# A change to a kernel

A Trainium2 kernel in raw Bass. Each change is traced through the code before it is run; then its result is given, and at the end why.

## The inputs

From the reference program:

~~~python
kernel_name = 'mk_gnn_resnorm_d1_gnn_r8_608c05'
~~~

The reference program's inputs, by name, type and shape:

~~~text
x: float32 [6250, 256]
src: int32 [200000]
dst: int32 [200000]
L0_gnn_W_gc: float32 [256, 256]
L0_gnn_b_gc: float32 [256]
L0_gnn_W_res: float32 [256, 256]
L0_gnn_b_res: float32 [256]
L0_gnn_Wg: float32 [256, 64]
L0_gnn_bg: float32 [64]
L0_gnn_w1: float32 [64, 256, 512]
L0_gnn_b1: float32 [64, 512]
L0_gnn_w2: float32 [64, 512, 256]
L0_gnn_b2: float32 [64, 256]
L0_gnn_gamma: float32 [256]
L0_gnn_beta: float32 [256]
~~~

## The kernel

This version passes the check below. Parts that the changes do not touch are left out, as marked.

~~~python
import concourse.bass as bass
from concourse import mybir
from contextlib import ExitStack
F32 = mybir.dt.float32
BF16 = mybir.dt.bfloat16
I32 = mybir.dt.int32
U32 = mybir.dt.uint32
I16 = mybir.dt.int16
ALU = mybir.AluOpType
ACT = mybir.ActivationFunctionType
AX = mybir.AxisListType
P = 128
N, D, EDGES = 6250, 256, 200000
H, EX, TOPK, CAP = 512, 64, 2, 1024
BN_EPS = LN_EPS = 1e-5
NT = -(-N // P)
LAST = N - (NT - 1) * P
NPAD = NT * P
EB = -(-EDGES // (P * P))
EFULL = EDGES // P
ETAIL = EDGES - EFULL * P
CPG = 8
COLS = EB * P
GCOLS = COLS // CPG
RING = 6
HOTS = 2
GROUPS = -(-EDGES // (P * CPG))
STEPS = -(-GROUPS // RING)
LASTQ = GROUPS - (STEPS - 1) * RING
LASTJ = -(-EDGES // P) - (GROUPS - 1) * CPG
HB = 32
HQ = 2
SLOTCH = CAP // P
SC = EX * SLOTCH
ROW_Q = RING - 1
BLOCK = 32
SP_ROWS = 96
ACT_ROWS = 8
ACT_TURNS = (P - SP_ROWS) // ACT_ROWS
MAIN = 3
TG = 7
NB = NT // TG
PAD_SRC = NPAD - 1
PAD_DST = 50 * P
UNUSED = 1.0e6
DVE_NORMS = 4
DK, HK = D // P, H // P
LO = P
HI = NPAD // LO
HBATCH = -(-(-(-EDGES // P)) // HB)
def graph_moe_kernel(nc, x, src, dst, W_gc, b_gc, W_res, b_res, Wg, bg, w1, b1, w2, b2, gamma, beta, out):
    ctx = ExitStack()
    with ctx:
        def sb(name, shape, dt=F32):
            return ctx.enter_context(nc.sbuf_tensor(name, shape, dt))
        def sem(name):
            return ctx.enter_context(nc.semaphore(name))
        table = nc.dram_tensor("table", (NPAD, D), F32, kind="Internal").ap()
        nodes = nc.dram_tensor("nodes", (NPAD, D), F32, kind="Internal").ap()
        y2 = nc.dram_tensor("y2", (TOPK * NPAD, D), F32, kind="Internal").ap()
# ... lines 61 to 69 left out
        zeros = sb("zeros", [P, 2 * D])
        wgc = sb("wgc", [P, DK, D])
        wres = sb("wres", [P, DK, D])
        wg = sb("wg", [P, DK, EX])
        bias = sb("bias", [P, D])
        bgb = sb("bgb", [P, EX])
        valid = sb("valid", [P, NT])
# ... lines 77 to 109 left out
        yS = sb("yS", [P, D])
        ytS = sb("ytS", [P, DK, P])
        lg = sb("lg", [P, EX])
        v8 = sb("v8", [P, 8])
# ... lines 114 to 137 left out
        b1r = sel[0:EX, :, :].rearrange("p k s -> p (k s)").bitcast(F32)
        b1T = sb("b1T", [P, HK, EX])
        b1e = sb("b1e", [P, HK])
        w1s = stage[:, 0:2 * DK * H].rearrange("p (b k h) -> p b k h", b=2, k=DK)
        w2s = stage[:, 2 * DK * H:4 * DK * H].rearrange("p (b j d) -> p b j d", b=2, j=HK)
        b2s = stage[:, 4 * DK * H:4 * DK * H + 2 * D].rearrange("p (b d) -> p b d", b=2)
        ybuf = stage[:, 0:4 * TG * D].rearrange("p (b k t d) -> p b k t d", b=2, k=TOPK, t=TG)
        sq = stage[:, 0:2 * TG * D].rearrange("p (b t d) -> p b t d", b=2, t=TG)
        arena = ring_low[:, :, :, :].rearrange("p a b c -> p (a b c)")
        taken_to = [0]
        def piece(n):
            taken_to[0] += n
            return arena[:, taken_to[0] - n:taken_to[0]]
        xg_pair = piece(2 * MAIN * D).rearrange("p (b k d) -> p b k d", b=2, k=MAIN)
        x30 = 4 * DK * H + 2 * D
        xg = [xg_pair[:, 0, :, :], xg_pair[:, 1, :, :],
              stage[:, x30:x30 + MAIN * D].rearrange("p (k d) -> p k d", k=MAIN)]
        AHEAD = len(xg)
        xgT = piece(MAIN * D).rearrange("p (k c r) -> p k c r", k=MAIN, c=DK)
        h1 = piece(MAIN * H).rearrange("p (k j r) -> p k j r", k=MAIN, j=HK)
        outs = piece(2 * MAIN * D).rearrange("p (b k d) -> p b k d", b=2, k=MAIN)
        xgx = piece(D)
        xgTx = piece(D).rearrange("p (c r) -> p c r", c=DK)
        late = hot_low[:, :, :].rearrange("p a b -> p (a b)")
        gb = late[:, 0:2 * D].rearrange("p (a d) -> p a d", a=2)
        h1x = late[:, 2 * D:2 * D + H].rearrange("p (j r) -> p j r", j=HK)
        outx = mS
        mean, var, vroot, scale = xS, yS, tS[:, 0:DK, :].rearrange("p c r -> p (c r)"), tS[:, DK:2 * DK, :].rearrange("p c r -> p (c r)")
        xtra_idx = sb("xtra_idx", [P, 2], I32)
        stats = srcT[:, 0:TG * 6].rearrange("p (t s) -> p t s", s=6)
        mv = srcT[:, TG * 6:TG * 6 + 2 * NT].rearrange("p (t s) -> p t s", s=2)
        banks = [ctx.enter_context(nc.psum_tensor(f"bank{i}", [P, 512], F32)) for i in range(8)]
# ... lines 170 to 174 left out
        GB = TG * D
        s0 = 3 * GB
        SFX = 656
# ... lines 178 to 182 left out
        SCALED = len(scaled)
# ... lines 184 to 186 left out
        src_loaded, dst_loaded, x_loaded, w_loaded = sem("src_loaded"), sem("dst_loaded"), sem("x_loaded"), sem("w_loaded")
        srch_f, dst_f = sem("srch_f"), sem("dst_f")
        tr_done, tr_copied = sem("tr_done"), sem("tr_copied")
        hots_ready, hist_mm = sem("hots_ready"), sem("hist_mm")
        mm_tr, mm_red, mm_row, nb_done = sem("mm_tr"), sem("mm_red"), sem("mm_row"), sem("nb_done")
        deg_ready, deg_sqrt, rs_ready = sem("deg_ready"), sem("deg_sqrt"), sem("rs_ready")
        h_ready = sem("h_ready")
        ha_ready, table_first, table_rest = sem("ha_ready"), sem("table_first"), sem("table_rest")
        acc_zero, numbers_ready = sem("acc_zero"), sem("numbers_ready")
        code_ready = sem("code_ready")
        listed, list_read, sp_starts = sem("listed"), sem("list_read"), sem("sp_starts")
        sp_rows = [sem(f"sp_rows{b}") for b in range(SP_ROWS // BLOCK)]
        rows_there, rows_placed, act_rows = sem("rows_there"), sem("rows_placed"), sem("act_rows")
        idx_ready = sem("idx_ready")
        gath = [sem(f"gath{q}") for q in range(RING)]
        hot_ready, group_mm, acc_added = sem("hot_ready"), sem("group_mm"), sem("acc_added")
        high_ones = sem("high_ones")
        hotx_ready, groupx_mm = sem("hotx_ready"), sem("groupx_mm")
        nd_recip, nd_root = sem("nd_recip"), sem("nd_root")
        nd_deg, nd_sqrt, nd_in, nd_tr, nd_t = sem("nd_deg"), sem("nd_sqrt"), sem("nd_in"), sem("nd_tr"), sem("nd_t")
        nd_proj, nd_y, nd_yst, nd_ytr, nd_yt, nd_logit = (sem("nd_proj"), sem("nd_y"), sem("nd_yst"), sem("nd_ytr"),
                                                          sem("nd_yt"), sem("nd_logit"))
        nd_pick, nd_rank, nd_sel, nd_slot = sem("nd_pick"), sem("nd_rank"), sem("nd_sel"), sem("nd_slot")
        y2_zeroed = sem("y2_zeroed")
        nd_stored = sem("nd_stored")
        slots_mm, tokens_clear, slots_ready = sem("slots_mm"), sem("tokens_clear"), sem("slots_ready")
        tables_done, gb_in, gap_ready, exp_ready = sem("tables_done"), sem("gb_in"), sem("gap_ready"), sem("exp_ready")
        b1_t = sem("b1_t")
        w1_in, w2_in, b2_in = ([sem(f"{w}_in{par}") for par in range(2)] for w in ("w1", "w2", "b2"))
        gathered = [[sem(f"gathered{b}{k}") for k in range(MAIN)] for b in range(AHEAD)]
        scattered = [[sem(f"scattered{par}{k}") for k in range(MAIN)] for par in range(2)]
        tokens_t, tokens_s, w1_free = sem("tokens_t"), sem("tokens_s"), sem("w1_free")
        l1_done = [sem(f"l1_done{k}") for k in range(MAIN)]
        l2_done = [sem(f"l2_done{k}") for k in range(MAIN)]
        h1_ready = [sem(f"h1_ready{k}") for k in range(MAIN)]
        out_ready = sem("out_ready")
        xtra_copied, xtra_gathered, xtra_t, xtra_s = sem("xtra_copied"), sem("xtra_gathered"), sem("xtra_t"), sem("xtra_s")
        xtra_l1, xtra_h, xtra_l2, xtra_out, xtra_scattered = (sem("xtra_l1"), sem("xtra_h"), sem("xtra_l2"), sem("xtra_out"),
                                                              sem("xtra_scattered"))
        xtra_all, pool_starts, act_starts = sem("xtra_all"), sem("pool_starts"), sem("act_starts")
        y2_in = [sem("y2_in0"), sem("y2_in1")]
        combined, mean_mm, centered, squared, sq_used, var_mm = (sem("combined"), sem("mean_mm"), sem("centered"),
                                                                 sem("squared"), sem("sq_used"), sem("var_mm"))
        var_ready, var_sqrt, lnvar_ready, lnvar_sqrt = sem("var_ready"), sem("var_sqrt"), sem("lnvar_ready"), sem("lnvar_sqrt")
        roots_ready, normed_d = sem("roots_ready"), sem("normed_d")
        normed, stored = sem("normed"), sem("stored")
        def nth(e, par):
            return e // 2 if isinstance(e, int) else (e - par) // 2
        def landed(e, par):
            return nth(e, par) * 16 + 16
        def prior_scatter(e, par):
            return nth(e, par) * 16
        def out_bank(k):
            return banks[6 + k % 2][:, 0:D]
        def ring(q):
            return ring_low[:, q, :, :] if q < RING // 2 else ring_high[:, q - RING // 2, :, :]
        def row_of(eng, reg):
            node = nc.s_assert_within(eng.snap(reg), 0, N - 1,
                                      skip_runtime_bounds_check_because="the list of sources holds nodes")
            return table[bass.ds(node, 1), :]
        def pool_chunks(q, final):
            if final:
                return LASTJ if q == LASTQ - 1 else CPG
            return CPG - 1 if q == ROW_Q else CPG
        iota_ps = banks[5][:, 3 * P:4 * P]
        block = ctx.enter_context(nc.Block())
        T_BANKS = (4, 5, 6, 7)
        NTR = -(-EB // 4)
        LISTS = 3
        def group_code(eng, g):
            return eng.value_load(code[0:1, bass.ds(g, 1)], min_val=0, max_val=(1 << 24) - 1)
        def field(eng, c, k):
            return nc.s_assert_within(eng.snap((c >> (6 * k)) & 63), 0, NT if k > 1 else NT - 1,
                                      skip_runtime_bounds_check_because="the tables hold tiles below NT")
        def a_tile(t):
            return nc.s_assert_within(t, 0, NT - 1, skip_runtime_bounds_check_because="the codes hold tiles below NT")
        DEPTH = 3
        def ticks_of_group(eng, c, tick):
            before = field(eng, c, 2)
            now = field(eng, c, 3)
            with eng.If(now > before):
                i = a_tile(before)
                def behind(k, stage):
                    with eng.If(i > k - 1):
                        stage(nc.s_assert_within(i - k, 0, NT - 1 - k,
                                                 skip_runtime_bounds_check_because="the branch holds it above zero"))
                tick(i, behind)
        def last_ticks(eng, tick):
            i = field(eng, group_code(eng, GROUPS - 1), 3)
            with eng.If(i < NT):
                with eng.Fori(i, NT) as t:
                    t = a_tile(t)
                    def behind(k, stage):
                        with eng.If(t > k - 1):
                            stage(nc.s_assert_within(t - k, 0, NT - 1 - k,
                                                     skip_runtime_bounds_check_because="the branch holds it above zero"))
                    tick(t, behind)
            for t in range(NT, NT + DEPTH):
                def behind(k, stage):
                    if t - k < NT:
                        stage(t - k)
                tick(None, behind)
        def inv_sqrt(dve, r, s, d):
            dve.reciprocal(r, s)
            dve.drain()
            dve.tensor_tensor(s, r, r, ALU.mult)
            dve.drain()
            dve.tensor_tensor(s, s, d, ALU.mult)
            dve.drain()
            dve.tensor_scalar(s, s, -0.5, 1.5, ALU.mult, ALU.add)
            dve.drain()
            dve.tensor_tensor(r, r, s, ALU.mult)
        @block.sync
        def _(sp):
# ... lines 301 to 311 left out
            sp.dma_start(wg[:, :, :], Wg.rearrange("(k p) n -> p k n", p=P)).then_inc(w_loaded, 16)
            sp.dma_start(bias[:, :], b_gc.partition_broadcast(P)).then_inc(w_loaded, 16)
            sp.dma_start(yS[:, :], b_res.partition_broadcast(P)).then_inc(w_loaded, 16)
            sp.dma_start(bgb[:, :], bg.partition_broadcast(P)).then_inc(w_loaded, 16)
# ... lines 316 to 319 left out
            for g in range(NB):
                sp.wait_ge((h_ready, ha_ready)[g % 2], g // 2 + 1)
                tv = table[g * TG * P:(g + 1) * TG * P, :].rearrange("(t p) r -> p t r", p=P)
                sp.dma_start(tv, scaled[g % SCALED]).then_inc(table_rest if g else table_first, 16)
            def weights(e, par, first):
                if not first:
                    sp.wait_ge(w1_free, e - 1)
                sp.dma_start(w1s[:, par, :, :], w1[bass.ds(e, 1), :, :].rearrange("o (k p) h -> p (o k) h", p=P)).then_inc(w1_in[par], 16)
                if not first:
                    for k in range(MAIN):
                        sp.wait_ge(l2_done[k], e - 1)
                    sp.wait_ge(out_ready, MAIN * e - MAIN + 1)
                sp.dma_start(w2s[:, par, :, :], w2[bass.ds(e, 1), :, :].rearrange("o (j p) d -> p (o j) d", p=P)).then_inc(w2_in[par], 16)
                sp.dma_start(b2s[:, par, :], b2[bass.ds(e, 1), :].rearrange("o d -> (o d)").partition_broadcast(P)).then_inc(b2_in[par], 16)
            row_regs = [sp.alloc_register(f"sp_row{r}") for r in range(BLOCK)]
            def list_rows(it, par):
                at = it * (RING * CPG * P) + (ROW_Q * CPG + CPG - 1) * P
                sp.dma_start(row_list[0:1, par, :], src[bass.ds(at, P)].rearrange("(o e) -> o e", o=1)).then_inc(listed, 16)
            def fetch_rows(it, par):
                sp.wait_ge(listed, it * 16 + 16)
                sp.sem_inc(sp_starts, 1)
                for b in range(SP_ROWS // BLOCK):
                    sp.load(row_regs, row_list[0:1, par, b * BLOCK:(b + 1) * BLOCK])
                    for r in range(BLOCK):
                        home = row_buf[b * BLOCK + r:b * BLOCK + r + 1, par, :]
                        sp.dma_start(home, row_of(sp, row_regs[r])).then_inc(sp_rows[b], 16)
                for b in range(SP_ROWS // BLOCK):
                    sp.wait_ge(sp_rows[b], it * (16 * BLOCK) + 16 * BLOCK)
                sp.sem_inc(rows_there, 1)
            sp.wait_ge(code_ready, 1)
            sp.wait_ge(nb_done, 1)
# ... lines 351 to 372 left out
            for par in range(2):
                for k in range(MAIN):
                    sp.wait_ge(scattered[par][k], 16 * EX // 2)
            sp.wait_ge(xtra_all, 1)
            for k in range(MAIN):
                sp.wait_ge(l2_done[k], EX)
            sp.wait_ge(out_ready, MAIN * EX + 1)
            y2t = y2.rearrange("(k t p) d -> p k t d", k=TOPK, p=P)
            for g in range(NB):
# ... lines 382 to 385 left out
            for g in range(NB):
                sp.wait_ge(normed, g + 1)
                if g == NB - 1:
                    sp.wait_ge(normed_d, 1)
                full = TG if g < NB - 1 else TG - 1
                r = g * TG * P
                sp.dma_start(out[r:r + full * P, :].rearrange("(t p) d -> p t d", p=P), acc[:, g * TG:g * TG + full, 0:D]).then_inc(stored, 16)
# ... lines 393 to 395 left out
        def _(pool):
# ... lines 397 to 412 left out
            def start():
                pool.sem_inc(pool_starts, 1)
# ... lines 415 to 417 left out
            pool.wait_ge(const_p, 7)
            def gather(it, first, final=False):
                for q in range(LASTQ if final else RING):
                    if first and q == RING // 2:
# ... lines 422 to 443 left out
            def load_slots(e):
                if e >= AHEAD:
                    pool.wait_ge(tokens_t, e - AHEAD + 1)
                    start()
                for k in range(MAIN):
                    col = e * SLOTCH + k
                    pool.indirect_dma_start(
                        out=xg[e % AHEAD][:, k, :], out_offset=None, in_=nodes[:, :],
                        in_offset=bass.IndirectOffsetOnAxis(ap=gidx[:, col:col + 1], axis=0),
                        bounds_check=last_node, oob_is_err=False).then_inc(gathered[e % AHEAD][k], 16)
            def store_slots(e, par):
                for k in range(MAIN):
                    col = e * SLOTCH + k
                    pool.wait_ge(out_ready, e * MAIN + (k + 2))
                    start()
                    pool.indirect_dma_start(
                        out=y2[:, :], out_offset=bass.IndirectOffsetOnAxis(ap=sidx[:, col:col + 1], axis=0),
                        in_=outs[:, par, k, :], in_offset=None,
                        bounds_check=last_row, oob_is_err=False).then_inc(scattered[par][k], 16)
            nextra = pool.alloc_register("pool_nextra")
            pool.reg_mov(nextra, 0)
            def extra_chunks(e, nch):
                with pool.If(nch > MAIN):
                    with pool.Fori(MAIN, nch) as k:
                        col = nc.s_assert_within(k + e * SLOTCH, 0, SC - 1,
                                                 skip_runtime_bounds_check_because="no expert has more than SLOTCH chunks")
# ... lines 470 to 487 left out
            def chunks_of(e):
                return pool.value_load(nch_i[0:1, e:e + 1], min_val=1, max_val=SLOTCH)
# ... lines 490 to 492 left out
            for e in range(EX):
# ... lines 494 to 496 left out
                store_slots(e, e % 2)
            pool.sem_inc(xtra_all, 1)
        @block.scalar
        def _(act):
# ... lines 501 to 516 left out
            act.activation(tmp[:, :], deg[:, :], ACT.Sqrt).then_inc(deg_sqrt, 1)
            act.sem_inc(nd_stored, 16)
            act.sem_inc(nd_yst, 1)
            act.wait_ge(x_loaded, 32)
            act.wait_ge(rs_ready, 1)
# ... lines 522 to 529 left out
            act.wait_ge(b1_t, 1)
            act.activation(b1T[:, :, :], banks[3][:, 0:HK * EX], ACT.Copy)
            act.drain()
            def indices(it, q, first):
                if not first:
                    act.wait_ge(gath[q], it * (16 * pool_chunks(q, False)))
                act.activation(ring_idx[:, q, :], srcT[:, bass.ds((it * RING + q) * CPG, CPG)], ACT.Copy).then_inc(idx_ready, 1)
            def tick(i, behind, sums=GROUPS):
                if i is not None:
                    act.activation(xS[:, :], xs[:, bass.ds(i, 1), :], ACT.Copy)
                    act.wait_ge(acc_added, sums)
                    act.activation(mS[:, :], acc[:, bass.ds(i, 1), 0:D], ACT.Copy).then_inc(nd_in, 1)
                    act.wait_ge(nd_deg, i + 1)
                    act.activation(tmp[:, bass.ds(i, 1)], deg[:, bass.ds(i, 1)], ACT.Sqrt).then_inc(nd_sqrt, 1)
                if i is not None:
                    act.wait_ge(nd_tr, i + 1)
                    act.activation(tS[:, :, :], banks[3][:, :], ACT.Copy).then_inc(nd_t, 1)
                def transposed_y(t):
                    act.wait_ge(nd_ytr, t + 1)
                    act.activation(ytS[:, :, :], banks[5][:, 0:D], ACT.Copy).then_inc(nd_yt, 1)
                behind(1, transposed_y)
                def keep_y(t):
                    act.wait_ge(nd_y, t + 1)
                    act.dma_start(nodes[bass.ds(t * P, P), :], yS[:, :]).then_inc(nd_stored, 16)
                    act.activation(acc[:, bass.ds(t, 1), 0:D], yS[:, :], ACT.Copy).then_inc(nd_yst, 1)
                behind(1, keep_y)
                if i is not None:
                    r, d, s = rs[:, bass.ds(i, 1)], deg[:, bass.ds(i, 1)], tmp[:, bass.ds(i, 1)]
                    act.wait_ge(nd_recip, i + 1)
# ... lines 559 to 561 left out
                    act.drain()
                    act.activation(s, s, ACT.Copy, scale=-0.5, bias=1.5)
                    act.drain()
                    act.activation(r, s, ACT.Identity, scale=r).then_inc(nd_root, 1)
            def group_ticks(g):
                ticks_of_group(act, group_code(act, g), lambda i, behind: tick(i, behind, g + 1))
            LEAD = RING
# ... lines 569 to 571 left out
            row_regs = [act.alloc_register(f"act_row{r}") for r in range(ACT_ROWS)]
            def fetch_rows(it, par, turn, first):
                r0 = SP_ROWS + turn * ACT_ROWS
                if turn == 0:
                    if first:
                        act.wait_ge(table_first, 16)
                        act.wait_ge(table_rest, 16 * (NB - 1))
                    else:
                        act.wait_ge(acc_added, it * RING)
                    act.wait_ge(listed, it * 16 + 16)
                    act.sem_inc(act_starts, 1)
                act.load(row_regs, row_list[0:1, bass.ds(par, 1), r0:r0 + ACT_ROWS])
                for r in range(ACT_ROWS):
                    act.dma_start(ring(ROW_Q)[r0 + r:r0 + r + 1, CPG - 1, 0:D], row_of(act, row_regs[r])).then_inc(act_rows, 16)
                if turn == ACT_TURNS - 1:
                    act.sem_inc(list_read, 1)
            def place_rows(it, par):
                act.wait_ge(rows_there, it + 1)
                act.sem_inc(act_starts, 1)
                act.activation(ring(ROW_Q)[0:SP_ROWS, CPG - 1, 0:D], row_buf[0:SP_ROWS, bass.ds(par, 1), :],
                               ACT.Copy).then_inc(rows_placed, 1)
            def step(it, first):
                par = 0 if first else nc.s_assert_within(act.snap(it & 1), 0, 1,
                                                         skip_runtime_bounds_check_because="it is a parity")
                for q in range(RING):
                    ahead = q + LEAD
                    indices(it + ahead // RING, ahead % RING, first and ahead < RING)
                    group_ticks(it * RING + q)
                    if q < ACT_TURNS:
                        fetch_rows(it, par, q, first)
                    if q == ACT_TURNS - 1:
                        place_rows(it, par)
            step(0, True)
            with act.Fori(1, STEPS - 1) as it:
                step(it, False)
            it = STEPS - 1
            for q in range(LASTQ):
                group_ticks(it * RING + q)
            last_ticks(act, tick)
            act.wait_ge(gap_ready, 1)
            act.activation(gate[:, :, 1], gate[:, :, 1], ACT.Exp).then_inc(exp_ready, 1)
            nextra = act.alloc_register("act_nextra")
            act.reg_mov(nextra, 0)
            def expert(e, first):
                act.drain()
                act.activation(b1e[:, :], b1T[:, :, bass.ds(e, 1)], ACT.Copy)
                act.drain()
                nch = act.value_load(nch_i[0:1, bass.ds(e, 1)], min_val=1, max_val=SLOTCH)
                def hidden(k):
                    for j in range(HK):
                        last = act.activation(h1[:, k, j, :], banks[2 + k][:, j * P:(j + 1) * P], ACT.Gelu,
                                              bias=b1e[:, j:j + 1])
                    last.then_inc(h1_ready[k], 1)
                for k in range(MAIN):
                    act.wait_ge(l1_done[k], e + 1)
                    if not first:
                        act.wait_ge(l2_done[k], e)
                    if k == 0:
                        hidden(k)
                    else:
                        act.sem_inc(act_starts, 1)
                        with act.If(nch > k):
                            hidden(k)
                        with act.Else():
                            act.sem_inc(h1_ready[k], 1)
                with act.If(nch > MAIN):
                    with act.Fori(MAIN, nch) as k:
                        act.reg_add(nextra, nextra, 1)
                        n = act.snap(nextra, min_val=1, max_val=EX * SLOTCH)
                        act.wait_ge(xtra_l1, n)
                        for j in range(HK):
                            last = act.activation(h1x[:, j, :], banks[5][:, j * P:(j + 1) * P], ACT.Gelu,
                                                  bias=b1e[:, j:j + 1])
                        last.then_inc(xtra_h, 1)
            expert(0, True)
            with act.Fori(1, EX) as e:
                expert(e, False)
            for g in range(NB):
                act.wait_ge(centered, g + 1)
                if g >= 2:
                    act.wait_ge(sq_used, g - 1)
                act.activation(sq[:, g % 2, :, :], acc[:, g * TG:(g + 1) * TG, 0:D], ACT.Square).then_inc(squared, 1)
            act.wait_ge(var_ready, 1)
            act.activation(vroot[:, :], var[:, :], ACT.Sqrt).then_inc(var_sqrt, 1)
            def normalise(g):
                act.wait_ge(roots_ready, g + 1)
                for t in range(TG if g < NB - 1 else TG - DVE_NORMS):
                    tile = g * TG + t
                    last = act.activation(acc[:, tile, 0:D], acc[:, tile, 0:D], ACT.Identity, bias=deg[:, tile:tile + 1],
                                          scale=rs[:, tile:tile + 1])
                last.then_inc(normed, 1)
            for g in range(NB):
                act.wait_ge(lnvar_ready, g + 1)
                act.activation(tmp[:, g * TG:(g + 1) * TG], deg[:, g * TG:(g + 1) * TG], ACT.Sqrt).then_inc(lnvar_sqrt, 1)
                if g:
                    normalise(g - 1)
            normalise(NB - 1)
        @block.vector
        def _(dve):
            dve.memset(raw_src[:, EB - 1, :], PAD_SRC)
            dve.memset(raw_dst[:, EB - 1, :], PAD_DST)
            dve.memset(xs[:, NT - 1, :], 0.0)
            dve.memset(zeros[:, :], 0.0)
            dve.drain().then_inc(ini, 1)
# ... lines 676 to 705 left out
            dve.wait_ge(numbers_ready, 1)
            def hist(i, first, n=HQ):
                for q in range(n):
                    if not first:
                        dve.wait_ge(hist_mm, i * HQ + (q - HQ + 1))
                    cols = bass.ds((i * HQ + q) * HB, HB)
                    dve.tensor_tensor(lo_hot[:, q, :, :], iota_n[:, 0:LO, :],
                                      loT[:, cols].unsqueeze(1).to_broadcast([P, LO, HB]), ALU.is_equal)
                    dve.tensor_tensor(hi_hot[:, q, :, :], iota_n[:, 0:HI, :],
                                      hiT[:, cols].unsqueeze(1).to_broadcast([P, HI, HB]),
                                      ALU.is_equal).then_inc(hots_ready, 1)
# ... lines 717 to 727 left out
            def scale_nodes(g):
                if g >= SCALED:
                    dve.wait_ge(table_first, 16)
                for t in range(TG):
                    tile = g * TG + t
                    last = dve.tensor_scalar(scaled[g % SCALED][:, t, :], xs[:, tile, :], rs[:, tile:tile + 1], None, ALU.mult)
                last.then_inc(h_ready, 1)
# ... lines 735 to 774 left out
            dve.wait_ge(w_loaded, 16 * 7)
            dve.tensor_tensor(bias[:, :], bias[:, :], yS[:, :], ALU.add)
            dve.drain()
            dve.tensor_copy(iota_ps, iota_f[:, :])
            dve.drain()
            extra = dve.alloc_register("dve_extra")
            dve.reg_mov(extra, 0)
            def one_hots(it, q, first=False):
                g = it * HOTS + q
                if not first:
                    dve.wait_ge(group_mm, g + 1)
                dve.tensor_scalar(dstq[:, q, :], dstT[:, bass.ds(g * CPG, CPG)], neg_base[:, bass.ds(g, 1)], None, ALU.add)
                dve.drain()
                dve.tensor_tensor(hot[q], iota_ps.unsqueeze(1).to_broadcast([P, CPG, P]),
                                  dstq[:, q, :].unsqueeze(2).to_broadcast([P, CPG, P]), ALU.is_equal).then_inc(hot_ready, 1)
            def extras(g, c, later):
                first_tile, last_tile = field(dve, c, 0), field(dve, c, 1)
                def rows_of(t):
                    dve.drain()
                    dve.tensor_scalar(dstx[:, :], dstT[:, bass.ds(g * CPG, CPG)], neg_tile[:, bass.ds(t, 1)], None, ALU.add)
                    dve.drain()
                    dve.tensor_tensor(hotx[:, :, :], iota_ps.unsqueeze(1).to_broadcast([P, CPG, P]),
                                      dstx[:, :].unsqueeze(2).to_broadcast([P, CPG, P]), ALU.is_equal).then_inc(hotx_ready, 1)
                def sum_of(t):
                    dve.reg_add(extra, extra, 1)
                    n = dve.snap(extra, min_val=1, max_val=GROUPS * NT)
                    dve.wait_ge(groupx_mm, n)
                    dve.tensor_tensor(acc[:, bass.ds(t, 1), :], acc[:, bass.ds(t, 1), :], banks[2][:, 0:D + 1], ALU.add)
# ... lines 803 to 819 left out
                def project(t):
                    r = rs[:, bass.ds(t, 1)]
                    dve.wait_ge(nd_root, t + 1)
                    dve.wait_ge(nd_proj, t + 1)
                    dve.wait_ge(nd_stored, t * 16 + 16)
                    dve.wait_ge(nd_yst, t + 1)
                    dve.tensor_tensor(yS[:, :], banks[4][:, D:2 * D], bias[:, :], ALU.add)
                    dve.drain()
                    dve.scalar_tensor_tensor(yS[:, :], banks[4][:, 0:D], r, yS[:, :], ALU.mult, ALU.add).then_inc(nd_y, 1)
# ... lines 829 to 885 left out
                    def later(q=q):
                        if q + 1 < HOTS:
                            one_hots(it, q + 1)
                        elif not final:
                            one_hots(it + 1, 0)
# ... lines 891 to 940 left out
            def to_sbuf(e):
                dve.wait_ge(tokens_t, e + 1)
                dve.tensor_copy(xgT[:, 0:2, :, :], banks[0][:, :])
                dve.tensor_copy(xgT[:, 2, :, :], banks[1][:, 0:D]).then_inc(tokens_s, 1)
            nextra = dve.alloc_register("dve_nextra")
            dve.reg_mov(nextra, 0)
            def extra_chunks(e, par, nch):
                with dve.If(nch > MAIN):
                    with dve.Fori(MAIN, nch) as k:
                        dve.reg_add(nextra, nextra, 1)
                        n = dve.snap(nextra, min_val=1, max_val=EX * SLOTCH)
                        dve.wait_ge(xtra_t, n)
                        dve.tensor_copy(xgTx[:, :, :], banks[1][:, D:2 * D]).then_inc(xtra_s, 1)
                        dve.wait_ge(b2_in[par], landed(e, par))
                        dve.wait_ge(xtra_l2, n)
                        dve.tensor_tensor(outx[:, :], banks[6][:, 0:D], b2s[:, par, :], ALU.add).then_inc(xtra_out, 1)
            def expert(e, par, first, final=False):
                nch = dve.value_load(nch_i[0:1, bass.ds(e, 1)], min_val=1, max_val=SLOTCH)
                extra_chunks(e, par, nch)
                if not final:
                    to_sbuf(e + 1)
                dve.wait_ge(b2_in[par], landed(e, par))
                for k in range(MAIN):
                    dve.wait_ge(l2_done[k], e + 1)
                    if not first:
                        dve.wait_ge(scattered[par][k], prior_scatter(e, par))
                    dve.tensor_tensor(outs[:, par, k, :], out_bank(k), b2s[:, par, :], ALU.add).then_inc(out_ready, 1)
            def add_beta(g):
                xv = xs[:, bass.ds(g * TG, TG), :]
                dve.tensor_tensor(xv, xv, gb[:, 1, :].unsqueeze(1).to_broadcast([P, TG, D]), ALU.add)
# ... lines 971 to 1009 left out
            def group_roots(g):
                v, root = deg[:, g * TG:(g + 1) * TG], rs[:, g * TG:(g + 1) * TG]
                dve.wait_ge(lnvar_sqrt, g + 1)
                inv_sqrt(dve, root, tmp[:, g * TG:(g + 1) * TG], v)
                dve.drain()
                dve.scalar_tensor_tensor(v, mv[:, g * TG:(g + 1) * TG, 0], -1.0, root, ALU.mult, ALU.mult).then_inc(roots_ready, 1)
# ... lines 1016 to 1038 left out
        def _(pe):
            pe.wait_ge(const_d, 1)
            n = 0
            for which in range(LISTS):
                if which < 2:
                    pe.wait_ge(srch_f, which + 1)
                    lists = stage[:, (2 + which) * COLS:(3 + which) * COLS]
                else:
                    pe.wait_ge(dst_f, 1)
                    lists = srcT[:, :]
# ... lines 1049 to 1059 left out
            last.then_inc(mm_tr, 1)
            def hist(i, first, n=HQ, final=False):
                for q in range(n):
                    pe.wait_ge(hots_ready, i * HQ + (q + 1))
                    for c in range(HB):
                        last = pe.matmul(banks[0][:, 0:HI], lo_hot[:, q, :, c], hi_hot[:, q, :, c],
                                         start=first and q == 0 and c == 0, stop=final and q == n - 1 and c == HB - 1,
                                         skip_group_check=True)
                    last.then_inc(hist_mm, 1)
# ... lines 1069 to 1077 left out
            def multiply(bank, hots, q, done, n):
                for j in range(n):
                    last = pe.matmul(bank[:, 0:D + 1], hots[:, j, :], ring(q)[:, j, :], start=j == 0, stop=j == n - 1)
                last.then_inc(done, 1)
            def tick(i, behind):
                def slots(t):
                    pe.wait_ge(nd_sel, t + (DEPTH + 1))
                    closing = isinstance(t, int) and t == NT - 1
                    for k in range(TOPK):
                        for a in range(2):
                            last = pe.matmul(banks[6 + a][:, :], lo1[:, k, a, :], sel[:, k, :], start=False,
                                             stop=closing and k == TOPK - 1, skip_group_check=True)
                    last.then_inc(nd_slot, 1)
                behind(3, slots)
                if i is not None:
                    pe.wait_ge(nd_in, i + 1)
                    for k in range(2 * DK):
                        last = pe.transpose(banks[3][:, k * P:(k + 1) * P], (mS if k < DK else xS)[:, (k % DK) * P:(k % DK + 1) * P],
                                            ident[:, :])
                    last.then_inc(nd_tr, 1)
                def places(t):
                    pe.wait_ge(nd_pick, t + (DEPTH + 1))
                    pe.matmul(banks[2][:, 5 * EX:6 * EX], tri[:, :], picked[:, :], start=True, stop=False)
                    pe.matmul(banks[2][:, 5 * EX:6 * EX], ones_b[:, :], taken[:, :], start=False, stop=True).then_inc(nd_rank, 1)
                behind(2, places)
                def transpose_y(t):
                    pe.wait_ge(nd_y, t + 1)
                    for k in range(DK):
                        last = pe.transpose(banks[5][:, k * P:(k + 1) * P], yS[:, k * P:(k + 1) * P], ident[:, :])
                    last.then_inc(nd_ytr, 1)
                behind(1, transpose_y)
                if i is not None:
                    pe.wait_ge(nd_t, i + 1)
                    for a in range(2):
                        for k in range(DK):
                            last = pe.matmul(banks[4][:, a * D:(a + 1) * D], tS[:, a * DK + k, :], (wgc, wres)[a][:, k, :],
                                             start=k == 0, stop=k == DK - 1)
                    last.then_inc(nd_proj, 1)
                def logits(t):
                    pe.wait_ge(nd_yt, t + 1)
                    for k in range(DK):
                        last = pe.matmul(banks[5][:, D:D + EX], ytS[:, k, :], wg[:, k, :], start=k == 0, stop=k == DK - 1)
                    last.then_inc(nd_logit, 1)
                behind(1, logits)
            pe.sem_inc(group_mm, HOTS)
            pe.sem_inc(nd_rank, DEPTH)
            pe.sem_inc(nd_slot, DEPTH + 1)
            pe.sem_inc(out_ready, 1)
            pe.wait_ge(w_loaded, 16 * 7)
            for j in range(HK):
                last = pe.transpose(banks[3][:, j * EX:(j + 1) * EX], b1r[:, j * P:(j + 1) * P], ident[0:EX, 0:EX])
            last.then_inc(b1_t, 1)
            zb = zeros[:, :].bitcast(BF16)
            pe.wait_ge(tr_copied, LISTS * NTR)
            for a in range(2):
                pe.matmul(banks[6 + a][:, :], zb[:, 0:P], zb[:, 0:SC], start=True, stop=False, skip_group_check=True)
            def step(it, first, final=False):
                for q in range(LASTQ if final else RING):
                    g = it * RING + q
                    c = group_code(pe, g)
                    first_tile, last_tile = field(pe, c, 0), field(pe, c, 1)
                    n = LASTJ if final and q == LASTQ - 1 else CPG
                    pe.wait_ge(gath[q], it * (16 * pool_chunks(q, False)) + 16 * pool_chunks(q, final))
                    if q == ROW_Q and not final:
                        pe.wait_ge(rows_placed, it + 1)
                        pe.wait_ge(act_rows, it * (16 * (P - SP_ROWS)) + 16 * (P - SP_ROWS))
                    if first and q == RING // 2:
                        pe.wait_ge(high_ones, 1)
                    pe.wait_ge(hot_ready, g + 1)
                    if not (first and q < 2):
                        pe.wait_ge(acc_added, g - 1)
                    multiply(banks[q % 2], hot[q % HOTS], q, group_mm, n)
                    with pe.If(last_tile > first_tile):
                        with pe.Fori(first_tile + 1, last_tile + 1) as t:
                            pe.reg_add(extra, extra, 1)
                            seen = pe.snap(extra, min_val=1, max_val=GROUPS * NT)
                            pe.wait_ge(hotx_ready, seen)
                            multiply(banks[2], hotx, q, groupx_mm, n)
                    ticks_of_group(pe, c, tick)
            step(0, True)
            with pe.Fori(1, STEPS - 1) as it:
                step(it, False)
            step(STEPS - 1, False, True)
            last_ticks(pe, tick)
            pe.matmul(banks[5][:, 2 * P:2 * P + EX], ones_b[:, :], taken[:, :], start=True, stop=True).then_inc(slots_mm, 1)
            nextra = pe.alloc_register("pe_nextra")
            pe.reg_mov(nextra, 0)
            ROUND = 2 * AHEAD
            def transpose_tokens(i, j, lead=False):
                b = j % AHEAD
                for k in range(MAIN):
                    pe.wait_ge(gathered[b][k], i * (16 * 2) + (j // AHEAD * 16 + 16))
                    for c in range(DK):
                        last = pe.transpose(banks[k // 2][:, (k % 2) * D + c * P:(k % 2) * D + (c + 1) * P],
                                            xg[b][:, k, c * P:(c + 1) * P], ident[:, :])
                        if k == 0 and c == 0 and not lead:
                            last.then_inc(w1_free, 1)
                last.then_inc(tokens_t, 1)
            def first_layer(bank, par, xt, done):
                for j in range(HK):
                    for c in range(DK):
                        last = pe.matmul(bank[:, j * P:(j + 1) * P], w1s[:, par, c, j * P:(j + 1) * P], xt[:, c, :],
                                         start=c == 0, stop=c == DK - 1)
                last.then_inc(done, 1)
            def second_layer(dst, par, h, *done):
                for j in range(HK):
                    last = pe.matmul(dst, h[:, j, :], w2s[:, par, j, :], start=j == 0, stop=j == HK - 1)
                return last
            def expert(i, j, final=False):
                e, par = i * ROUND + j, j % 2
                nch = pe.value_load(nch_i[0:1, bass.ds(e, 1)], min_val=1, max_val=SLOTCH)
                pe.wait_ge(w1_in[par], landed(e, par))
                pe.wait_ge(tokens_s, e + 1)
                for k in range(MAIN):
                    if k == 0:
                        first_layer(banks[2 + k], par, xgT[:, k, :, :], l1_done[k])
                    else:
                        with pe.If(nch > k):
                            first_layer(banks[2 + k], par, xgT[:, k, :, :], l1_done[k])
                        with pe.Else():
                            pe.sem_inc(l1_done[k], 1)
                with pe.If(nch > MAIN):
                    with pe.Fori(MAIN, nch) as k:
                        pe.reg_add(nextra, nextra, 1)
                        n = pe.snap(nextra, min_val=1, max_val=EX * SLOTCH)
                        pe.wait_ge(w2_in[par], landed(e, par))
                        pe.wait_ge(out_ready, e * MAIN + 1)
                        pe.wait_ge(xtra_gathered, n * 16)
                        for c in range(DK):
                            last = pe.transpose(banks[1][:, D + c * P:D + (c + 1) * P], xgx[:, c * P:(c + 1) * P], ident[:, :])
                        last.then_inc(xtra_t, 1)
                        pe.wait_ge(xtra_s, n)
                        first_layer(banks[5], par, xgTx, xtra_l1)
                        pe.wait_ge(xtra_h, n)
                        second_layer(banks[6][:, 0:D], par, h1x).then_inc(xtra_l2, 1)
                        pe.wait_ge(xtra_out, n)
                        pe.transpose(banks[5][:, 0:P], ident[:, :], ident[:, :])
                if not final:
                    transpose_tokens(i, j + 1)
                pe.wait_ge(w2_in[par], landed(e, par))
                pe.wait_ge(out_ready, e * MAIN + 1)
                for k in range(MAIN):
                    if k == 0:
                        pe.wait_ge(h1_ready[k], e + 1)
                        second_layer(out_bank(k), par, h1[:, k, :, :]).then_inc(l2_done[k], 1)
                    else:
                        with pe.If(nch > k):
                            pe.wait_ge(h1_ready[k], e + 1)
                            if k == 2:
                                pe.wait_ge(out_ready, e * MAIN + 2)
                            second_layer(out_bank(k), par, h1[:, k, :, :]).then_inc(l2_done[k], 1)
                        with pe.Else():
                            pe.sem_inc(l2_done[k], 1)
            transpose_tokens(0, 0, True)
            pe.wait_ge(tables_done, 1)
            with pe.Fori(0, EX // ROUND) as i:
                for j in range(ROUND):
                    expert(i, j)
            for j in range(EX % ROUND):
                expert(EX // ROUND, j, j == EX % ROUND - 1)
            for g in range(NB):
                pe.wait_ge(combined, g + 1)
                for t in range(TG):
                    tile = g * TG + t
                    last = pe.matmul(banks[0][:, 0:D], (ones_last if tile == NT - 1 else ones)[:, :], acc[:, tile, 0:D],
                                     start=tile == 0, stop=tile == NT - 1)
            last.then_inc(mean_mm, 1)
            for g in range(NB):
                pe.wait_ge(squared, g + 1)
                for t in range(TG):
                    tile = g * TG + t
                    last = pe.matmul(banks[1][:, 0:D], (ones_last if tile == NT - 1 else ones)[:, :], sq[:, g % 2, t, :],
                                     start=tile == 0, stop=tile == NT - 1)
                last.then_inc(sq_used, 1)
            pe.drain().then_inc(var_mm, 1)
_INS = ['x', 'src', 'dst', 'L0_gnn_W_gc', 'L0_gnn_b_gc', 'L0_gnn_W_res', 'L0_gnn_b_res', 'L0_gnn_Wg', 'L0_gnn_bg',
        'L0_gnn_w1', 'L0_gnn_b1', 'L0_gnn_w2', 'L0_gnn_b2', 'L0_gnn_gamma', 'L0_gnn_beta']
_OUTS = [((6250, 256), 'float32')]
def kernel(**inputs):
    import numpy as _np
    import concourse.bacc as _bacc
    from concourse import mybir as _mybir
    from concourse.bass_utils import run_bass_kernel_spmd as _run
    nc = _bacc.Bacc("TRN2", target_bir_lowering=False, num_devices=1)
    arrays, args = {}, []
    for name in _INS:
        a = _np.ascontiguousarray(inputs[name])
        arrays[f"in_{name}_dram"] = a
        args.append(nc.dram_tensor(f"in_{name}_dram", a.shape, _mybir.dt.from_np(a.dtype), kind="ExternalInput").ap())
    for i, (shape, dtype) in enumerate(_OUTS):
        dt = _mybir.dt.from_np(_np.dtype(dtype))
        args.append(nc.dram_tensor(f"out_{i}_dram", shape, dt, kind="ExternalOutput").ap())
# ... lines 1270 to 1273 left out
~~~

## The check

Each version is built for the chip and then run in the instruction-level simulator with its race detector on. The run must end, and the outputs must be finite and agree with the reference within bounds. A version can fail by a data race, a semaphore race, a deadlock, NaN or inf, wrong values, a read of memory that it has not written, or a refusal by the build. The simulator fills memory that was never written with NaN and refuses most reads of bytes that still belong to an earlier tile.

## Change 1, to the kernel above

~~~diff
--- before.py
+++ after.py
@@ -223,7 +223,7 @@
         xtra_copied, xtra_gathered, xtra_t, xtra_s = sem("xtra_copied"), sem("xtra_gathered"), sem("xtra_t"), sem("xtra_s")
         xtra_l1, xtra_h, xtra_l2, xtra_out, xtra_scattered = (sem("xtra_l1"), sem("xtra_h"), sem("xtra_l2"), sem("xtra_out"),
                                                               sem("xtra_scattered"))
-        xtra_all, pool_starts, act_starts = sem("xtra_all"), sem("pool_starts"), sem("act_starts")
+        xtra_all, pool_starts, act_starts, pe_starts = sem("xtra_all"), sem("pool_starts"), sem("act_starts"), sem("pe_starts")
         y2_in = [sem("y2_in0"), sem("y2_in1")]
         combined, mean_mm, centered, squared, sq_used, var_mm = (sem("combined"), sem("mean_mm"), sem("centered"),
                                                                  sem("squared"), sem("sq_used"), sem("var_mm"))
@@ -622,18 +622,30 @@
                         last = act.activation(h1[:, k, j, :], banks[2 + k][:, j * P:(j + 1) * P], ACT.Gelu,
                                               bias=b1e[:, j:j + 1])
                     last.then_inc(h1_ready[k], 1)
-                for k in range(MAIN):
-                    act.wait_ge(l1_done[k], e + 1)
-                    if not first:
+                act.wait_ge(l1_done[0], e + 1)
+                if not first:
+                    for k in range(2):
                         act.wait_ge(l2_done[k], e)
-                    if k == 0:
-                        hidden(k)
-                    else:
-                        act.sem_inc(act_starts, 1)
-                        with act.If(nch > k):
-                            hidden(k)
-                        with act.Else():
-                            act.sem_inc(h1_ready[k], 1)
+                act.sem_inc(act_starts, 1)
+                with act.If(nch > 1):
+                    for half in range(2):
+                        if half:
+                            act.wait_ge(l1_done[1], e + 1)
+                        for j in range(2 * half, 2 * half + 2):
+                            last = act.activation(h1[:, 0:2, j, :], banks[2 + half][:, j % 2 * 2 * P:(j % 2 + 1) * 2 * P], ACT.Gelu,
+                                                  bias=b1e[:, j:j + 1])
+                        last.then_inc(h1_ready[half], 1)
+                with act.Else():
+                    hidden(0)
+                    act.sem_inc(h1_ready[1], 1)
+                act.wait_ge(l1_done[2], e + 1)
+                if not first:
+                    act.wait_ge(l2_done[2], e)
+                act.sem_inc(act_starts, 1)
+                with act.If(nch > 2):
+                    hidden(2)
+                with act.Else():
+                    act.sem_inc(h1_ready[2], 1)
                 with act.If(nch > MAIN):
                     with act.Fori(MAIN, nch) as k:
                         act.reg_add(nextra, nextra, 1)
@@ -1188,14 +1200,21 @@
                 nch = pe.value_load(nch_i[0:1, bass.ds(e, 1)], min_val=1, max_val=SLOTCH)
                 pe.wait_ge(w1_in[par], landed(e, par))
                 pe.wait_ge(tokens_s, e + 1)
-                for k in range(MAIN):
-                    if k == 0:
-                        first_layer(banks[2 + k], par, xgT[:, k, :, :], l1_done[k])
-                    else:
-                        with pe.If(nch > k):
-                            first_layer(banks[2 + k], par, xgT[:, k, :, :], l1_done[k])
-                        with pe.Else():
-                            pe.sem_inc(l1_done[k], 1)
+                pe.sem_inc(pe_starts, 1)
+                with pe.If(nch > 1):
+                    for j in range(HK):
+                        for c in range(DK):
+                            last = pe.matmul(banks[2 + j // 2][:, j % 2 * 2 * P:(j % 2 + 1) * 2 * P], w1s[:, par, c, j * P:(j + 1) * P],
+                                             xgT[:, 0:2, c, :], start=c == 0, stop=c == DK - 1)
+                        if j % 2:
+                            last.then_inc(l1_done[j // 2], 1)
+                with pe.Else():
+                    first_layer(banks[2], par, xgT[:, 0, :, :], l1_done[0])
+                    pe.sem_inc(l1_done[1], 1)
+                with pe.If(nch > 2):
+                    first_layer(banks[4], par, xgT[:, 2, :, :], l1_done[2])
+                with pe.Else():
+                    pe.sem_inc(l1_done[2], 1)
                 with pe.If(nch > MAIN):
                     with pe.Fori(MAIN, nch) as k:
                         pe.reg_add(nextra, nextra, 1)
@@ -1216,18 +1235,25 @@
                     transpose_tokens(i, j + 1)
                 pe.wait_ge(w2_in[par], landed(e, par))
                 pe.wait_ge(out_ready, e * MAIN + 1)
-                for k in range(MAIN):
-                    if k == 0:
-                        pe.wait_ge(h1_ready[k], e + 1)
-                        second_layer(out_bank(k), par, h1[:, k, :, :]).then_inc(l2_done[k], 1)
-                    else:
-                        with pe.If(nch > k):
-                            pe.wait_ge(h1_ready[k], e + 1)
-                            if k == 2:
-                                pe.wait_ge(out_ready, e * MAIN + 2)
-                            second_layer(out_bank(k), par, h1[:, k, :, :]).then_inc(l2_done[k], 1)
-                        with pe.Else():
-                            pe.sem_inc(l2_done[k], 1)
+                pe.sem_inc(pe_starts, 1)
+                with pe.If(nch > 1):
+                    for half in range(2):
+                        pe.wait_ge(h1_ready[half], e + 1)
+                        for k in range(2):
+                            for j in range(2 * half, 2 * half + 2):
+                                last = pe.matmul(out_bank(k), h1[:, k, j, :], w2s[:, par, j, :], start=j == 0, stop=j == HK - 1)
+                            if half:
+                                last.then_inc(l2_done[k], 1)
+                with pe.Else():
+                    pe.wait_ge(h1_ready[0], e + 1)
+                    second_layer(out_bank(0), par, h1[:, 0, :, :]).then_inc(l2_done[0], 1)
+                    pe.sem_inc(l2_done[1], 1)
+                with pe.If(nch > 2):
+                    pe.wait_ge(h1_ready[2], e + 1)
+                    pe.wait_ge(out_ready, e * MAIN + 2)
+                    second_layer(out_bank(2), par, h1[:, 2, :, :]).then_inc(l2_done[2], 1)
+                with pe.Else():
+                    pe.sem_inc(l2_done[2], 1)
             transpose_tokens(0, 0, True)
             pe.wait_ge(tables_done, 1)
             with pe.Fori(0, EX // ROUND) as i:
~~~

### Trace

1. Hunks in order.
- Semaphore list: adds `pe_starts`.
- Scalar `expert`: chunks 0 and 1 become one pair when `nch > 1`. It reads `banks[2 + half]`, writes `h1[:, 0:2, j, :]`, and increments `h1_ready[half]`. An Else runs `hidden(0)`. Chunk 2 keeps its own branch.
- Tensor first layer: for `nch > 1`, matmuls of 256 columns from `xgT[:, 0:2, c, :]` go to `banks[2 + j // 2]`, with `l1_done[j // 2]` after odd j. Chunk 2 keeps bank 4.
- Tensor second layer: for `nch > 1`, two halves run over banks 6 and 7, with `l2_done[k]` in half 1. Else and chunk 2 are separate.

2. Does the new PSUM layout agree between writer and reader? HK = 4, DK = 2, P = 128. The writer puts j=0 in bank 2 columns 0:256, j=1 in bank 2 256:512, j=2 in bank 3 0:256, and j=3 in bank 3 256:512. Within 256 columns, chunk 0 is the first 128 and chunk 1 the second. The reader at half=0 takes j=0,1 from bank 2 and at half=1 takes j=2,3 from bank 3, at `j % 2 * 2 * P`. The output `h1[:, 0:2, j, :]` walks k then r, the same order. The bias is `b1e[:, j:j + 1]`, correct for both chunks. In the Else, `first_layer(banks[2], ...)` uses j*128 columns and `hidden(0)` reads j*128. Both branches agree.

3. Operand legality. The moving operand steps 256 elements twice and then 128 contiguous, all after dim 0. There are 256 output columns, 1 KiB, inside one 2 KiB bank. The Trainium skill's TensorE page allows a moving operand of 128×512. The activation reads 256 fp32 columns from PSUM and writes SBUF with a k step of 512 elements. Printed calls such as `act.activation(tS[:, :, :], banks[3][:, :], ACT.Copy)` show that ranks may differ with equal counts. No printed matmul has a rank-3 moving operand against a rank-2 output. The sizes match, 256 and 256, so the remaining doubt is only the builder's shape test.

4. Accumulation bits. The PSUM page of the Trainium skill says that a start clears the whole bank's bits, not its data. In bank 2, group j=0 has finished c=1 before j=1 starts. In the second layer, k=0 opens bank 6 and k=1 opens bank 7. Half 1 continues with start False at j=2,3. No start enters bank 6 between its j=0 and j=3, since chunk 2 comes later. Sums stay intact across the wait on `h1_ready[1]`.

5. Does TensorE write a bank that ScalarE reads? Half 0 reads bank 2 after `l1_done[0]`, attached to j=1's last matmul. TensorE is then in bank 3, later 4. Half 1 reads bank 3 after `l1_done[1]`. For expert e+1, bank 2 is rewritten after TensorE has waited `h1_ready[0]` ≥ e+1 and bank 3 after `h1_ready[1]` ≥ e+1, each attached to the last activation of its half. With nch = 1, only bank 2 was read and `h1_ready[0]` is awaited. Bank 4 is covered by `pe.wait_ge(h1_ready[2], e + 1)` whenever nch > 2.

6. Overwrites of `h1`. At e=0 there is no prior reader in this phase. The arena aliases the ring, whose TensorE readers precede the first layer in program order, and matmuls complete in that order. At e=1 the pair waits for `l2_done[0]` and `l2_done[1]` ≥ 1, attached to the j=3 matmuls. At e=63 both must be 63. Chunk 2 keeps `act.wait_ge(l2_done[2], e)`. Within one expert, ScalarE writes j=2,3 of both chunks while TensorE reads j=0,1. For chunk 0, j=0,1 occupy elements 0:256, and for chunk 1, 512:768. The writes occupy 256:512 and 768:1024. These are disjoint bytes, although their spans interleave.

7. Could a half-1 matmul read `h1` too early? j=2,3 of both chunks are issued after `h1_ready[1]`, whose increment sits on the j=3 activation. ScalarE is a strict FIFO, and the increment rides on the producer. Data is there.

8. Banks 6 and 7. `pe.wait_ge(out_ready, e * MAIN + 1)` with the seed of 1 means all 3e earlier adds are done: 1, 4, and 190 for e = 0, 1, 63. Chunk 2 reuses bank 6 after `e * MAIN + 2`, so chunk 0's add has read it. VectorE may read bank 6 while bank 7 is finished: different banks. With nch = 1 the sequencer raises `l2_done[1]` and `l2_done[2]` early, but VectorE first waits for `l2_done[0]`, and TensorE does not return to those banks before `out_ready`.

9. Is any sequencer increment unordered with an engine increment of the same semaphore? Suppose expert e has nch=2 and e+1 has nch=1. `l1_done[1]` at e rode on a matmul, ScalarE waited for it, and TensorE waited for `h1_ready[1]` before reaching e+1. `h1_ready[1]` at e was awaited by TensorE before `l2_done[1]`, for which ScalarE waits before its Else at e+1. `l2_done[1]` at e was awaited by VectorE, whose adds TensorE awaits. In the reverse order the sequencer increment precedes issue of the later matmul or activation. ScalarE no longer waits on `l1_done[1]` with nch=1, but the count stays one per expert, so the next wait for e+2 still needs the next increment. `pe_starts` is never awaited in printed lines and reaches 128. About 140 semaphores are named, below the 256 on the core, of which some are reserved.

10. Weights. `w1_free` rides on the first transpose of the next tokens, after all first-layer matmuls. The `w2s` reload waits for all three `l2_done[k]` ≥ e-1. With nch > 1, k=0 and k=1 both increment after their own j=3, so every read of that parity is over. With nch = 1, `l2_done[0]` carries the real completion.

11. Deadlock with expert e. TensorE needs only `w1_in` and `tokens_s` to raise all three `l1_done`. ScalarE needs those and `l2_done` of e-1, already issued by TensorE. With nch > MAIN, TensorE waits for `xtra_h`. ScalarE reaches the extras after chunk 2, which asks only for e-1 from the second layer. No cycle forms. The VectorE `to_sbuf(e + 1)` overwrites `xgT` after `tokens_t`, behind the paired matmuls that read it. The middle of `extra_chunks` on Pool is left out and is untouched.

12. Moved reads. `xgT[:, 0:2, c, :]` is written whole by `tensor_copy(xgT[:, 0:2, :, :], banks[0][:, :])` before `tokens_s` ≥ e+1, and `h1` chunk 1 is read only where nch > 1, the same condition under which it is written.

13. Weighing. No fault was found. The riskiest new access is ScalarE's write of `h1[:, 0:2, 2:4, :]` beside TensorE's reads of j=0,1. It is closed by disjoint bytes and by `pe.wait_ge(h1_ready[half], e + 1)`. The residual risk is a builder objection to the mixed rank matmul or a coarse overlap test. The forecast is that the check is passed.

Verdict before the run: it passes the check (chance of passing: 88 in 100).

### Result

The version deadlocked.

~~~text
DeadlockException: Deadlock detected!
simulate(): machine quiescent with 19 timeline(s) still parked — deadlock:
  Core 0: PE waits for PL, PL waits for DVE, DVE waits for PE.
  The program has branches, so an instruction said to be still to come may never run.
  Core 0: PE is stuck at I-14263 (Matmult, kernel.py:1183): gathered10 (Sem185) is 16 and must be >= 32. PL I-3560 (DMACopy, kernel.py:450) would add 16, but comes 26 instructions after I-3503, where PL is stuck; 19 more instructions would add to it.
  Core 0: PL is stuck
~~~

## Trying a fix

PE waits in `transpose_tokens` for `gathered10` (`gathered[1][0]`) to reach 32. With `i` = 0 that count and buffer mean a token index of 4. The change's first-layer `for j in range(HK)` reuses the name of `expert(i, j)`'s parameter and leaves it at 3 when the kernel is built. So `transpose_tokens(i, j + 1)` asks for index 4 in expert 0 instead of 1. Only expert 1's load has landed: 16. Pool reaches `load_slots(4)` after the instruction where it waits for DVE, likely `store_slots(0)`'s `out_ready`. DVE's `to_sbuf(1)` needs `tokens_t` at 2, which only the blocked PE can give. The repair must keep the parameter, so the loop variable is renamed. The second-layer loop repeats the slip, harmlessly so far because no later line of `expert` uses `j`, and is renamed as well.

~~~diff
--- before.py
+++ after.py
@@ -1203,10 +1203,10 @@
                 pe.sem_inc(pe_starts, 1)
                 with pe.If(nch > 1):
-                    for j in range(HK):
+                    for hj in range(HK):
                         for c in range(DK):
-                            last = pe.matmul(banks[2 + j // 2][:, j % 2 * 2 * P:(j % 2 + 1) * 2 * P], w1s[:, par, c, j * P:(j + 1) * P],
+                            last = pe.matmul(banks[2 + hj // 2][:, hj % 2 * 2 * P:(hj % 2 + 1) * 2 * P], w1s[:, par, c, hj * P:(hj + 1) * P],
                                              xgT[:, 0:2, c, :], start=c == 0, stop=c == DK - 1)
-                        if j % 2:
-                            last.then_inc(l1_done[j // 2], 1)
+                        if hj % 2:
+                            last.then_inc(l1_done[hj // 2], 1)
                 with pe.Else():
                     first_layer(banks[2], par, xgT[:, 0, :, :], l1_done[0])
@@ -1241,6 +1241,6 @@
                         pe.wait_ge(h1_ready[half], e + 1)
                         for k in range(2):
-                            for j in range(2 * half, 2 * half + 2):
-                                last = pe.matmul(out_bank(k), h1[:, k, j, :], w2s[:, par, j, :], start=j == 0, stop=j == HK - 1)
+                            for hj in range(2 * half, 2 * half + 2):
+                                last = pe.matmul(out_bank(k), h1[:, k, hj, :], w2s[:, par, hj, :], start=hj == 0, stop=hj == HK - 1)
                             if half:
                                 last.then_inc(l2_done[k], 1)
~~~

With the parameter intact, expert 0 transposes index 1, whose `gathered10` count of 16 has landed, and each later expert asks for its own successor. The rename alters no address, bank or count inside the loops. What remains is a fault the deadlock hid: ScalarE writes `h1[:, 0:2, j, :]` for j of 2 and 3 beside TensorE's reads of j of 0 and 1. Their bytes are disjoint though their spans interleave, so this weighs little. Chance of passing: 88 in 100.

The patched version passed the check.

The pass confirms that the rebound `j` was the deadlock's cause, and the overlap that the forecast called a hidden fault is none: its bytes are disjoint. The patch cures the fault and gives up neither overlap nor any part of the change. The second-layer rename was not run alone, so nothing shows that it is needed. `store_slots(0)` rests on left-out Pool lines and stays a guess, marked likely; the patched version was not run on a chip.

## Why change 1 failed

The rule is Python's scoping, applied to code that builds a program. A `for` loop rebinds a name for the rest of its function, and `with pe.If(nch > 1)` neither opens a scope nor keeps the loop from running at build time, so the rebinding holds for every expert, whatever its `nch`. Before the change the `j` loops sat inside `first_layer` and `second_layer`, whose own scopes protected the parameter. A chip would hang too (not run), because the emitted wait itself cannot be met.

The trace in hindsight. Step 11 went wrong. Its words on ScalarE and `l2_done` of e-1 hold, but its conclusion "No cycle forms" is false: the unchanged `transpose_tokens(i, j + 1)` stands between the first and second layers, and its `gathered` wait was never evaluated. Step 10 likewise took its transpose for that of the next tokens. Both assumed that `j` still held the expert's position in the round, although step 2 had just run `j` from 0 to 3 by hand.

The doubts of steps 3 and 13 did not come true. The failing version was already built, and the patched version keeps the same mixed-rank matmul and the same interleaved `h1` spans and passes.

To carry over. When a helper's loop is written inline in a function that builds the program, check whether its loop variable rebinds a parameter or another local name that is still used, and evaluate every later use of that name, unchanged lines included, with the loop's final value.
